# A change to a kernel

A Trainium2 kernel in raw Bass. Each change is traced through the code before it is run; then its result is given, and at the end why.

## The inputs

From the reference program:

~~~python
kernel_name = 'mk_gnn_preln_d4_gnn_r32_3cae65'
~~~

The reference program's inputs, by name, type and shape:

~~~text
x: float32 [3125, 128]
src: int32 [50000]
dst: int32 [50000]
edge_attr_64: float32 [50000, 64]
edge_weight: float32 [50000]
L0_gnn_fc_w: float32 [128, 128]
L0_gnn_fc_b: float32 [128]
L0_gnn_conv_w: float32 [2, 128, 128]
L0_gnn_conv_b: float32 [2, 128]
L0_gnn_bn_gamma: float32 [3, 128]
L0_gnn_bn_beta: float32 [3, 128]
L1_gnn_W_node: float32 [128, 128]
L1_gnn_W_edge: float32 [128, 64]
L1_gnn_a: float32 [4, 96]
L2_gnn_Wq: float32 [128, 128]
L2_gnn_bq: float32 [128]
L2_gnn_Wk: float32 [128, 128]
L2_gnn_bk: float32 [128]
L2_gnn_Wv: float32 [128, 128]
L2_gnn_bv: float32 [128]
L2_gnn_Wo: float32 [128, 128]
L2_gnn_bo: float32 [128]
L3_gnn_Wt: float32 [2, 128, 128]
L3_gnn_bt: float32 [2, 128]
L3_gnn_Wg: float32 [2, 128]
L3_gnn_bg: float32 [2]
~~~

## The kernel

This version passes the check below. Parts that the changes do not touch are left out, as marked.

~~~python
import concourse.bass as bass
from concourse import mybir
from contextlib import ExitStack
F32 = mybir.dt.float32
# ... lines 5 to 10 stand in the diff
P = 128
D = 128
N = 3125
E = 50000
NB = (N + P - 1) // P
NP = NB * P
TAIL = N - (NB - 1) * P
LANES = 125
COLS = E // LANES
BATCH = 16
BATCHES = COLS // BATCH
KEYS = 32
# ... lines 23 to 29 stand in the diff
ITERS = GROUPS // RING
LONG = 8
REC = 8
# ... lines 33 to 50 stand in the diff
PASSES = ["sum", "sum", "part", "part", "block", "block"]
HEADS = {2: 4, 3: H}
WIDTH = {0: D, 1: D, 2: D + 4, 3: 2 * D, 4: D, 5: D}
DEEP = 8
SW = {k: D + HEADS[k] for k in HEADS}
WW = {2: D + 8, 3: D + 2 * H + 1}
def groups_before(k, kinds):
# ... lines 58 to 67 stand in the diff
    yield 0
    with eng.Fori(1, n, 1) as i:
        yield i
def rounds(eng, n):
    yield 0
    with eng.Fori(1, n - 1, 1) as i:
        yield i
    yield n - 1
def eights(eng, peeled):
    for g in range(LONG * peeled):
        yield g, g % LONG, g // LONG
    with eng.Fori(peeled, GROUPS // LONG, 1) as i:
        for u in range(LONG):
            yield LONG * i + u, u, i
    for g in range(GROUPS // LONG * LONG, GROUPS):
# ... lines 83 to 94 stand in the diff
    return [(PACKS_A_GROUP * (g - FIRST_PACK) + r, r) for r in range(PACKS_A_GROUP if g >= FIRST_PACK else 0)]
def pairs(eng):
    for p in range(4):
        yield p, p, 0
    with eng.Fori(1, PAIRS // 4, 1) as i:
# ... lines 100 to 104 left out
    (step, count) = ap.ap[-1]
# ... lines 106 to 108 left out
def there(g, before=GROUPS):
    return not isinstance(g, int) or 0 <= g < before
def gnn_kernel(nc, x, src, dst, edge_attr, edge_weight, fc_w, fc_b, conv_w, conv_b, bn_gamma, bn_beta,
               W_node, W_edge, a_vec, Wq, bq, Wk, bk, Wv, bv, Wo, bo, Wt, bt, Wg, bg, out):
    ctx = ExitStack()
    with ctx:
        def sb(name, shape, dt=F32):
            return ctx.enter_context(nc.sbuf_tensor(name, shape, dt))
        def sem(name):
            return ctx.enter_context(nc.semaphore(name))
        rec_dram = nc.dram_tensor("rec_dram", (P * TILES + (P - LANES) * COLS, REC), F32).ap()
# ... lines 120 to 129 stand in the diff
        ident = sb("ident", [P, P])
        tri = sb("tri", [P, P])
# ... lines 132 to 134 left out
        pool2 = sb("pool2", [P, 13104])
        rows = pool2[:, 0:RING * G * D].rearrange("p (a t f) -> p a t f", a=RING, t=G)
        OH = pool2[:, RING * G * D:2 * RING * G * D].rearrange("p (a t n) -> p a t n", a=RING, t=G)
        FT = pool2[:, 13104 - NP:13104]
        arena = sb("arena", [P, 3 * NB * D + NB * 8 + 2 * TILES * H])
        big = arena[:, 0:3 * NB * D + NB * 8]
        ZT = big[:, 0:NP]
        HT = big[:, NP:2 * NP]
# ... lines 143 to 174 left out
        recS = sb("recS", [P, TILES, REC])
        S = arena[:, 3 * NB * D + NB * 8:3 * NB * D + NB * 8 + TILES * H]
        recU = S[:, :].rearrange("p (t r) -> p t r", r=REC)
        key = sb("key", [P, TILES])
        blk_i = sb("blk_i", [P, TILES], I32)
        MT = arena[:, 3 * NB * D + NB * 8 + TILES * H:3 * NB * D + NB * 8 + 2 * TILES * H]
# ... lines 181 to 194 left out
        tot = sb("tot", [P, NB])
        within = sb("within", [P, NB])
        of_block = sb("of_block", [P, 4])
        of_block_i = sb("of_block_i", [P, 1], I32)
        tcount = sb("tcount", [P, 4, NB])
# ... lines 200 to 231 left out
        last = sb("last", [P, TILES])
# ... lines 233 to 238 left out
        rtab = arena[:, DEEP * G * WIDTH[2]:DEEP * G * WIDTH[2] + (PAIRS + 1) * SLOTS * 4]
        def by_slot(ap):
            return ap.rearrange("p (h t) -> p t h", t=SLOTS)
        sg16 = sb("sg16", [P, 2, 2 * G, H])
        full = sb("full", [P, P])
# ... lines 244 to 249 stand in the diff
        COUNTED = G * (P + NB)
        counts = [pool2[0:LANES, COUNTED // 2 * i:COUNTED // 2 * (i + 1)].bitcast(BF16) for i in range(12)]
# ... lines 252 to 254 left out
        ohd = pool2[0:LANES, 0:COLS * KEYS // 2].bitcast(BF16).rearrange("p (c k) -> p c k", k=KEYS)
# ... lines 256 to 263 left out
        SMALL0 = 13104 - NP + 4 * COLS
        later = pool2[0:LANES, SMALL0:SMALL0 + 500].bitcast(BF16).rearrange("p (a e) -> p a e", e=LANES)
        picked = pool2[0:LANES, SMALL0 + 500:SMALL0 + 500 + BATCH * NB].rearrange("p (t s) -> p t s", s=NB)
        behind = pool2[0:LANES, SMALL0 + 900:SMALL0 + 900 + BATCH]
        looked = pool2[0:LANES, SMALL0 + 916:SMALL0 + 916 + BATCH]
        counted = [big[:, LOOK0 + 400 * i:LOOK0 + 400 * (i + 1)].rearrange("p (q j s) -> p q j s", q=4, j=4) for i in range(2)]
        quarter = pool2[:, SMALL0 + 1508:SMALL0 + 1512]
        identb = pool2[:, SMALL0 + 932:SMALL0 + 932 + P // 2].bitcast(BF16)
        same_key = pool2[:, SMALL0 + 996:SMALL0 + 996 + P]
# ... lines 273 to 304 stand in the diff
        rows8 = [rows[:, i] for i in range(RING)]
        rows8 += [ACC[:, G * D * i:G * D * (i + 1)].rearrange("p (t f) -> p t f", t=G) for i in range(3)]
# ... lines 307 to 330 left out
        s_pre = sem("s_pre")
# ... lines 332 to 389 left out
        s_itemrow = sem("s_itemrow")
        s_itemv = sem("s_itemv")
        s_itemp = sem("s_itemp")
        s_itemc = sem("s_itemc")
        s_kept_items = [sem(f"s_kept_items{i}") for i in range(PACKS_A_GROUP)]
        s_cast = sem("s_cast")
# ... lines 396 to 398 left out
        s_part = sem("s_part")
# ... lines 400 to 402 left out
        s_bite = s_dstb
# ... lines 404 to 441 left out
        s_dve = sem("s_dve")
# ... lines 443 to 481 left out
        def _(sp):
# ... lines 483 to 495 left out
            sp.dma_start(rec_rows, recS[:, :, :].rearrange("p t r -> p (t r)")).then_inc(s_recinit, 16)
# ... lines 497 to 505 left out
            for k, v in enumerate([bq, bk, bv]):
                sp.dma_start(bqkv[:, k, :], v.rearrange("(o f) -> o f", o=1).broadcast_to([P, D])).then_inc(s_load_w, 16)
            sp.dma_start(bgb[:, :], bg.rearrange("(o f) -> o f", o=1).broadcast_to([P, 2])).then_inc(s_load_w, 16)
            TABS = {0: TAB[:, :, 0:D], 1: TAB[:, :, 0:D], 2: TAB[:, :, 0:D + 4],
                    3: QKV[:, :, D:3 * D]}
            def store(to, of, landed, c, n):
                if n == 4:
                    sp.dma_start(to[c * 4 * P:(c + 1) * 4 * P, :].rearrange("(b p) f -> p b f", p=P), of[:, 4 * c:4 * c + 4, :]).then_inc(landed, 16)
                else:
# ... lines 515 to 525 stand in the diff
                store(tab_dram[0], TABS[0], s_stored[0], c, n)
            for r in range(3):
                sp.wait_ge(s_scat[r], 16 * G * ((COLS // G - 1 - r) // 3 + 1))
            sp.dma_start(recU[:, 0:EARLY, :].rearrange("p t r -> p (t r)"), rec_rows[:, 0:EARLY * REC]).then_inc(s_recf, 16)
            sp.dma_start(recU[:, EARLY:TILES, :].rearrange("p t r -> p (t r)"), rec_rows[:, EARLY * REC:TILES * REC]).then_inc(s_recl, 16)
            for k in range(1, 4):
                for c, n in T_CH:
                    if k == 3:
                        sp.wait_ge(s_kv, 2 * c + (n + 1) // 2)
                    else:
# ... lines 536 to 542 stand in the diff
                    sp.dma_start(tiles[0:3 * P, :].rearrange("(c p) e -> p c e", p=P), dTb[:, 0:3, :]).then_inc(s_dst, 16)
                    sp.dma_start(tiles[3 * P:TILES, :], dTb[0:TILES - 3 * P, 3, :]).then_inc(s_dst, 16)
                    sp.wait_ge(s_dst, 32)
                    for b in range(PACKS):
                        sp.wait_ge(s_itemc, C_PICKS + 2 * (b + 1))
                        sp.dma_start(items_dram[:, PACK * P * b:PACK * P * (b + 1)], packed[b % PACKS_A_GROUP]).then_inc(s_kept_items[b % PACKS_A_GROUP], 16)
                if k in HEADS:
                    n0 = groups_before(k, ("part",))
                    for g in range(GROUPS):
                        if n0 or g >= 4:
                            sp.wait_ge(s_sq, n0 + g - 3)
                        sp.dma_start(dstb[:, g % 4, :, :].rearrange("p t n -> p (t n)"),
                                     dst_dram[g:g + 1, :].broadcast_to([P, G * P])).then_inc(s_dstb[g % 4], 16)
            for b in range(PACKS_A_GROUP):
                sp.wait_ge(s_kept_items[b], 16 * ((PACKS - 1 - b) // PACKS_A_GROUP + 1))
# ... lines 558 to 568 stand in the diff
            sp.wait_ge(s_out, 16 * CHUNKS)
            for k in range(4):
                sp.wait_ge(s_stored[k], 16 * CHUNKS)
        @block.gpsimd
        def _(pool):
            nc.gpsimd.iota(iota_i[:, :], pattern=[[1, 512]], base=0, channel_multiplier=0).then_inc(s_iota, 1)
            nc.gpsimd.iota(lane_i[:, :], pattern=[[0, 1]], base=0, channel_multiplier=1).then_inc(s_iota, 1)
            nc.gpsimd.iota(key_i[:, :], pattern=[[1, P]], base=P, channel_multiplier=-1).then_inc(s_iota, 1)
            nc.gpsimd.memset(rec_all[:, :, :], 0.0).then_inc(s_recbase, 1)
            nc.gpsimd.memset(recS[:, :, :], 0.0).then_inc(s_recz, 1)
            pool.wait_ge(s_recz, 1)
            nc.gpsimd.memset(recS[:, :, R_DST], float(P)).then_inc(s_recdef, 1)
# ... lines 581 to 593 left out
            for k in range(4):
# ... lines 595 to 597 left out
                for g in range(GROUPS):
                    if k == 0 and g == EARLY // G:
                        pool.wait_ge(s_idx, 2)
                    if k in HEADS:
                        to, landed = wide[k][:, g % DEEP], s_slot[g % DEEP]
                        if g >= DEEP:
                            pool.wait_ge(s_msg, groups_before(k, ("part",)) + g - DEEP + 1)
                    elif k in IN_PSUM:
                        to, landed = rows8[g % LONG], s_slot[g % LONG]
                        if g >= LONG:
                            pool.wait_ge(s_part, groups_before(k, ("sum",)) + g - LONG + 1)
                    else:
                        to, landed = rows[:, g % RING], s_rows[g % RING]
# ... lines 611 to 617 left out
        def _(act):
            done = [0]
# ... lines 620 to 623 left out
            def link(ins):
                done[0] += 1
                ins.then_inc(s_act, 1)
                act.wait_ge(s_act, done[0])
# ... lines 628 to 644 left out
            def made(stage, bias=None):
                def work(c, n):
                    g = before(stage, c, MADE)
                    act.wait_ge(s_made, g + 1)
                    to, of = ZT[:, c * 512:c * 512 + n * P], made_bank(stage, c)[:, 0:n * P]
# ... lines 650 to 686 left out
            def pair_counts(c):
                act.wait_ge(s_both, c + 1)
                of = bank[4 + c % 4][:, :].rearrange("p (g k) -> p g k", k=P)
                for j in range(4):
                    lo, hi = KEYS * j, KEYS * (j + 1)
# ... lines 692 to 711 left out
            def sort_records():
                def keep(g, half):
                    act.wait_ge(s_sorted, g + 1)
                    act.sem_inc(s_gate, 1)
                    nc.scalar.activation(recS[:, bass.ds(G * g, G), :],
                                         bank[2][:, 0:G * REC].rearrange("p (t r) -> p t r", r=REC), ACT.Copy).then_inc(s_perm, 1)
# ... lines 718 to 732 left out
                act.wait_ge(s_perm, GROUPS)
                act.sem_inc(s_recs, 1)
            def item_tables():
                for c in range(4):
                    act.wait_ge(s_itemp, c + 3)
                    if c == 0:
                        act.wait_ge(s_itemv, V_TILES)
                    nc.scalar.activation(turned_fields[0:CHUNK_T, c].rearrange("p a e -> p (a e)"), bank[7][0:CHUNK_T, 0:3 * P], ACT.Copy).then_inc(s_itemc, 1)
# ... lines 741 to 748 stand in the diff
                        act.wait_ge(s_itemp, P_PICKS + 2 * b + part + 1)
                        if part == 0 and not peeled:
                            act.wait_ge(s_kept_items[slot], 16 * i)
                        nc.scalar.activation(packed[slot][:, 512 * part:512 * (part + 1)], bank[7][:, :], ACT.Copy).then_inc(s_itemc, 1)
                act.wait_ge(s_dst, 32)
                for b in range(PACKS_A_GROUP):
# ... lines 755 to 767 left out
            def part_pass(k):
# ... lines 769 to 772 left out
                def transposed(g, half, slot, loads):
                    act.wait_ge(s_dstb[slot], loads)
# ... lines 775 to 802 left out
                def exponents(p):
# ... lines 804 to 809 left out
                    for half in range(2):
# ... lines 811 to 813 left out
                        to = weighed[k][:, half, :, :]
# ... lines 815 to 870 left out
                if k == 2:
                    act.wait_ge(s_kept, PAIRS)
                    for b0 in range(0, NB, G):
                        n = min(G, NB - b0)
                        _, lasts = nc.values_load_multi_w_load_instructions(
# ... lines 876 to 885 left out
            for layer in range(3):
# ... lines 887 to 896 left out
                for c, n in T_CH:
                    to = HT if layer == 0 else FT
# ... lines 899 to 915 left out
        def _(pe):
# ... lines 917 to 958 left out
            def back(stage):
                def work(c, n):
# ... lines 961 to 971 left out
                    of = HT if stage < 3 else ZT
# ... lines 973 to 1094 left out
            for b in range(BATCHES):
                places(b)
                if b + 1 < BATCHES:
                    turned_keys(b + 1)
# ... lines 1099 to 1111 stand in the diff
                    for step in range(4):
                        buf, kind = 4 * r + step, step % 2
# ... lines 1114 to 1139 left out
            def block_regs(g):
                _, vals = nc.values_load_multi_w_load_instructions(
# ... lines 1142 to 1163 left out
            def sum_pass(k):
                if k in IN_PSUM:
                    return long_pass(k)
                for i in steps(pe, ITERS):
                    for q in range(RING):
# ... lines 1169 to 1176 left out
                        last.then_inc(s_part, 1)
# ... lines 1178 to 1181 left out
            def turn_fields(c):
                pe.wait_ge(s_itemv, V_FIELDS)
                if c:
                    pe.wait_ge(s_itemc, c)
                else:
                    pe.wait_ge(s_etab, (PAIRS + 3) // 4)
                for a in range(3):
                    last = nc.tensor.matmul(bank[7][0:CHUNK_T, P * a:P * (1 + a)], fields[:, a, CHUNK_T * c:CHUNK_T * (c + 1)], identw,
                                            start=True, stop=True)
                last.then_inc(s_itemp, 1)
# ... lines 1192 to 1205 stand in the diff
                    pe.wait_ge(s_itemv, V_TILES + 2 * b + 2)
                pe.wait_ge(s_itemc, C_PICKS + 2 * b + part)
                for j in range(4):
                    lo, hi = P * (4 * part + j), P * (4 * part + j + 1)
                    last = nc.tensor.matmul(bank[7][:, P * j:P * (j + 1)], onehots[slot][0][:, lo:hi], onehots[slot][1][:, lo:hi],
                                            start=True, stop=True)
                last.then_inc(s_itemp, 1)
# ... lines 1213 to 1220 left out
            def long_pass(k):
                edge_columns()
                clear_sums(k)
                for g, slot, i in eights(pe, 2):
                    vals = block_regs(g)
                    pe.wait_ge(s_ohw, G * (GROUPS + g + 1))
                    pe.wait_ge(s_slot[slot], long_loads(slot, i))
# ... lines 1228 to 1237 left out
                    last.then_inc(s_part, 1)
# ... lines 1239 to 1250 left out
            def turn_sums(c, n):
                pe.wait_ge(s_weighted, before(7, c, SUMS) + 1)
                if c >= 2:
                    pe.wait_ge(s_nodes, c - 1)
# ... lines 1255 to 1278 stand in the diff
                n0 = groups_before(k, ("part",))
                p0 = n0 // 2
                ww = WW[k]
                def fetch(g, half):
                    vals = block_regs(g)
# ... lines 1284 to 1367 left out
        def _(dve):
            done = [0]
            asked = [0]
            v = nc.vector
            def link(ins):
                done[0] += 1
                ins.then_inc(s_dve, 1)
                dve.wait_ge(s_dve, done[0])
            def queued(ins):
                done[0] += 1
                ins.then_inc(s_dve, 1)
# ... lines 1379 to 1488 left out
            with dve.Fori(0, NB, 1) as b:
                v.scalar_tensor_tensor(tblk[:, :], iota[:, 0:TILES], tcount[:, 1, bass.ds(b, 1)], tblk[:, :],
                                       ALU.is_ge, ALU.add).then_inc(s_masked, 1)
# ... lines 1492 to 1497 left out
            link(v.tensor_scalar(mreset[:, 0:PAIRS * SLOTS].rearrange("p (a t) -> p a t", t=SLOTS)[:, :, 1:SLOTS],
                                 key[:, :].rearrange("p (a t) -> p a t", t=2 * G), -BIG, None, ALU.mult))
            link(v.tensor_scalar(stat[:, 0, :], tcount[:, 1, :], -1.0, 0.0, ALU.add, ALU.max))
            link(v.tensor_copy(tlast_i[:, :], stat[:, 0, :]))
            link(v.tensor_single_scalar(tlast_i[:, :], tlast_i[:, :], 4, ALU.arith_shift_right))
# ... lines 1503 to 1552 stand in the diff
            for i in rounds(dve, COLS // G // 10):
                for r in range(5):
                    if there(i - 1):
                        dve.wait_ge(s_hmm, 5 * i + r - 4)
                    for both in range(2):
                        g = 10 * i + 2 * r + both
                        for kind, (blk, loc) in enumerate(((e_blk[:, :], rec[:, :, R_DST]), (e_sblk[:, :], e_sloc[:, :]))):
                            buf = 4 * r + 2 * both + kind
                            v.tensor_tensor(ohlo[buf], counting.unsqueeze(1).to_broadcast([LANES, G, P]),
                                            loc[:, bass.ds(G * g, G)].unsqueeze(2).to_broadcast([LANES, G, P]), ALU.is_equal).then_inc(s_hoh, 1)
                            v.tensor_tensor(ohhi[buf], counting[:, 0:NB].unsqueeze(1).to_broadcast([LANES, G, NB]),
                                            blk[:, bass.ds(G * g, G)].unsqueeze(2).to_broadcast([LANES, G, NB]), ALU.is_equal).then_inc(s_hoh, 1)
# ... lines 1565 to 1579 left out
            def norm_stats(c, n, half=HALF):
                for b in range(4 * c, 4 * c + n):
                    queued(v.bn_stats(lnst[:, b, :], X[:, b, :]))
                dve.wait_ge(s_dve, done[0])
# ... lines 1584 to 1609 left out
            def add_to_x(stage):
                def work(c, n):
                    of = turned_back(stage, c, n)
# ... lines 1613 to 1626 left out
            def table_by_degree(stage):
                def work(c, n):
                    of = turned_back(stage, c, n)
# ... lines 1630 to 1640 left out
            def head_table(c, n):
                of = turned_back(3, c, n)
# ... lines 1643 to 1652 left out
            def gated_table(stage):
                def work(c, n):
                    of = turned_back(stage, c, n)
# ... lines 1656 to 1681 left out
            def block_regs(g, n=G):
                _, vals = nc.values_load_multi_w_load_instructions(
# ... lines 1684 to 1708 left out
            def edge_columns():
# ... lines 1710 to 1716 left out
                dve.wait_ge(s_dve, done[0])
# ... lines 1718 to 1728 left out
            def item_fields():
# ... lines 1730 to 1733 left out
                link(v.tensor_single_scalar(field_i, src_i, P - 1, ALU.bitwise_and))
                link(v.tensor_copy(fields[:, 0, :], field_i))
                link(v.tensor_single_scalar(field_i, src_i, 7, ALU.arith_shift_right))
                link(v.tensor_copy(fields[:, 1, :], field_i))
                link(v.tensor_scalar(fields[:, 1, :], fields[:, 1, :], float(P), None, ALU.mult))
# ... lines 1739 to 1744 stand in the diff
                                    ALU.add, ALU.is_equal).then_inc(s_itemv, 1)
            def item_onehots(b, slot):
                dve.wait_ge(s_itemp, P_PICKS + 2 * (b - 3) + 2)
                for e in range(2):
                    v.tensor_tensor(onehots[slot][e].rearrange("p (w n a) -> p w n a", w=PACK, a=2),
                                    iotab.rearrange("p (n a) -> p n a", a=2).unsqueeze(1).to_broadcast([P, PACK, P // 2, 2]),
                                    ends[e][:, bass.ds(PACK * b, PACK), :].unsqueeze(2).to_broadcast([P, PACK, P // 2, 2]),
                                    ALU.is_equal).then_inc(s_itemv, 1)
            def long_pass(k):
                parts = groups_before(k, ("sum",))
                def prepare(g, slot):
                    if there(g - LONG):
                        dve.wait_ge(s_part, parts + g - LONG + 1)
                    for j in range(G):
                        one = recS[:, bass.ds(G * g + j, 1), :].rearrange("p t r -> p (t r)")
                        v.tensor_scalar(OH8[slot][:, j, :], iota[:, 0:P], one[:, R_DST:R_DST + 1], one[:, R_W:R_W + 1],
                                        ALU.is_equal, ALU.mult).then_inc(s_ohw, 1)
                dve.wait_ge(s_dve, done[0])
                dve.sem_inc(s_free, 1)
                for g, slot, i in eights(dve, 2):
                    early = isinstance(g, int) and g < FIRST_PACK
                    if early:
# ... lines 1767 to 1769 left out
                        elif g == 1:
                            edge_columns()
                        elif g == 2:
# ... lines 1773 to 1780 stand in the diff
                            dve.wait_ge(s_itemc, C_PICKS)
                    elif there(g + 1):
                        prepare(g + 1, (slot + 1) % LONG)
                    for b, at in packs(g, slot, i):
                        if there(b, PACKS):
                            item_onehots(b, at)
                dve.wait_ge(s_dst, 32)
                for b in range(PACKS_A_GROUP):
# ... lines 1789 to 1803 stand in the diff
                def prepare(g, q):
                    if there(g - RING):
                        dve.wait_ge(s_part, g - RING + 1)
                    for j in range(G):
                        one = recU[:, bass.ds(G * g + j, 1), :].rearrange("p t r -> p (t r)")
                        v.tensor_scalar(OH[:, q % RING, j, :], iota_p, one[:, R_DST:R_DST + 1], one[:, R_W:R_W + 1],
                                        ALU.is_equal, ALU.mult).then_inc(s_ohw, 1)
# ... lines 1811 to 1825 left out
                for i in rounds(dve, ITERS):
                    for q in range(RING):
                        g = RING * i + q
                        vals = block_regs(g)
# ... lines 1830 to 1835 left out
                        dve.wait_ge(s_part, g + 1)
# ... lines 1837 to 1846 left out
            def part_pass(k):
# ... lines 1848 to 1852 left out
                def score_rows(p, i, u, half):
                    g = 2 * p + half
                    slot = 2 * u + half
# ... lines 1856 to 1898 left out
                def below_maximum(p, sl):
# ... lines 1900 to 1904 left out
                    found = bank[3][:, 0:P].rearrange("p (t h) -> p t h", h=H)[:, :, 0:heads]
                    v.tensor_tensor(sm16[:, :, 0:heads], sg16[:, sl, :, 0:heads], found, ALU.subtract).then_inc(s_sub, 1)
                def marked_maxima(p):
                    found = bank[3][:, 0:P].rearrange("p (t h) -> p t h", h=H)[:, :, 0:heads]
# ... lines 1909 to 1919 left out
                def reference_tops(p, which):
                    n = p0 + p
                    size = SLOTS * heads
                    found = sums[k][:, which, :, sw:sw + heads]
# ... lines 1924 to 2205 left out
~~~

## The check

Each version is built for the chip and then run in the instruction-level simulator with its race detector on. The run must end, and the outputs must be finite and agree with the reference within bounds. A version can fail by a data race, a semaphore race, a deadlock, NaN or inf, wrong values, a read of memory that it has not written, or a refusal by the build. The simulator fills memory that was never written with NaN and refuses most reads of bytes that still belong to an earlier tile. The race detector takes semaphore waits and drains, with what follows from them, as order. Queue order serves between TensorE's matmuls and transposes, except in the row-tile case below; on another engine it does not order a compute instruction's write after an earlier compute instruction's read, whatever the distance. It also counts as data races, when nothing orders them, two engines on one PSUM bank and 32-partition quadrant, reads included; two matmuls from different row tiles of one tiling mode into one bank and quadrant; and two Pool instructions in which different Q7 cores both read or both write the same 16 partitions, the cores being counted from each operand's start partition. A wait on an engine's compute instruction covers its earlier compute instructions. Most reads of SBUF or PSUM bytes last written under another tensor's name are refused, padding included.

## Change 1, to the kernel above

~~~diff
--- before.py
+++ after.py
@@ -5,6 +5,7 @@
 BF16 = mybir.dt.bfloat16
 I32 = mybir.dt.int32
 U32 = mybir.dt.uint32
+U8 = mybir.dt.uint8
 ALU = mybir.AluOpType
 ACT = mybir.ActivationFunctionType
 AX = mybir.AxisListType.X
@@ -23,7 +24,12 @@
 EARLY = 64
 TILES = (E // P + NB + 15) // 16 * 16
 G = 8
+FIRSTS = 640
+PACK = 8
 PAIRS = TILES // (2 * G)
+ITEMS = FIRSTS + TILES
+PACKS = ITEMS // PACK
+CHUNK_T = TILES // 4
 GROUPS = TILES // G
 SLOTS = 2 * G + 1
 RING = 4
@@ -33,18 +39,14 @@
 R_SRC, R_DST, R_W, R_E = 0, 1, 2, 4
 H = 8
 AW = D + H
-ITEMS = 1024
-PACK = 8
-PACKS = ITEMS // PACK
 PACKS_A_GROUP = 3
-FIRST_PACK = 9
-BITE = 8
-BITES = ITEMS // BITE
-CHUNK_T = TILES // 4
+FIRST_PACK = 8
+HELD = 6
 V_FIELDS, V_TILES = 3, 7
 P_FIELDS, P_PICKS = 6, 10
 C_FIELDS, C_PICKS = 4, 8
-ROWS_THERE = 65
+ROWS_THERE = 96
+FAR = 4096.0
 BIG = 1.0e30
 EPS = 1e-5
 F_MAX = 3.4028234e38
@@ -58,10 +60,12 @@
     return sum(GROUPS for q in PASSES[:k] if q in kinds)
 def deep_rows(k, g):
     return 16 * G * (sum((GROUPS - 1 - g % DEEP) // DEEP + 1 for q in range(1, k)) + 1)
-def bite_loads(k, i):
-    return row_loads(4, -4) + 16 * (BITES // LONG * (k - 4) + i + 1)
+def bite_loads(k, n):
+    pair = n // 2
+    a_pass = 32 * ((PACKS // 2 - 1 - pair % 4) // 4 + 1)
+    return row_loads(4, -4) + a_pass * (k - 4) + 32 * (pair // 4 + 1)
 def parts_before(k):
-    return groups_before(min(k, 4), ("sum",)) + BITES * max(k - 4, 0)
+    return groups_before(min(k, 4), ("sum",)) + (PACKS + 1) * max(k - 4, 0)
 def row_loads(k, g):
     return 16 * (GROUPS // 4 * sum(1 for q in PASSES[:k] if q == "part") + g // 4 + 1)
 def steps(eng, n):
@@ -83,12 +87,12 @@
         yield g, g % LONG, g // LONG
 def long_loads(slot, i):
     return 16 * G * (i + 1)
-def bites(eng):
-    for u in range(LONG):
-        yield u, u, 0
-    with eng.Fori(1, BITES // LONG, 1) as i:
-        for u in range(LONG):
-            yield LONG * i + u, u, i
+def bites():
+    firsts = FIRSTS // PACK
+    order = []
+    for q in range(GROUPS):
+        order += list(range(firsts * q // GROUPS, firsts * (q + 1) // GROUPS)) + [firsts + q]
+    return enumerate(order)
 def packs(g, u, i):
     if not isinstance(g, int):
         return [(PACKS_A_GROUP * (LONG * i + u - FIRST_PACK) + r, r) for r in range(PACKS_A_GROUP)]
@@ -120,10 +124,10 @@
         rec_rows = rec_dram[0:P * TILES, :].rearrange("(p t) r -> p (t r)", p=P)
         dst_dram = nc.dram_tensor("dst_dram", (GROUPS, G * P), BF16).ap()
         tab_dram = [nc.dram_tensor(f"tab{k}_dram", (N, WIDTH[k]), F32).ap() for k in range(4)]
-        items_dram = nc.dram_tensor("items_dram", (P, ITEMS * P), BF16).ap()
-        tile_dram = nc.dram_tensor("tile_dram", (1, ITEMS), F32).ap()
-        behind_dram = nc.dram_tensor("behind_dram", (1, ITEMS), BF16).ap()
-        where_dram = nc.dram_tensor("where_dram", (1, 2 * ITEMS), I32).ap()
+        items_dram = nc.dram_tensor("items_dram", (P, ITEMS * P), U8).ap()
+        tile_dram = nc.dram_tensor("tile_dram", (1, FIRSTS), F32).ap()
+        behind_dram = nc.dram_tensor("behind_dram", (1, FIRSTS), BF16).ap()
+        where_dram = nc.dram_tensor("where_dram", (1, 2 * TILES), I32).ap()
         lane_i = sb("lane_i", [P, 1], I32)
         iota = sb("iota", [P, 512])
         lane = sb("lane", [P, 1])
@@ -244,6 +248,7 @@
         fwd = sb("fwd", [P, P])
         sm = sb("sm", [P, G, H])
         sm16 = sb("sm16", [P, 2 * G, H])
+        later_behind = sb("later_behind", [P, TILES], BF16)
         identw = fwd[:, 0:P // 2].bitcast(BF16)
         iotab = fwd[:, P // 2:P].bitcast(BF16)
         onesw = full[:, 0:P // 2].bitcast(BF16)
@@ -273,32 +278,33 @@
         same_before = pool2[:, SMALL0 + 1124:SMALL0 + 1124 + P]
         key_before = pool2[:, SMALL0 + 1252:SMALL0 + 1252 + P]
         key_i = pool2[:, SMALL0 + 1380:SMALL0 + 1380 + P].bitcast(I32)
-        reached = pool2[:, 0:7 * ITEMS // 2].bitcast(BF16).rearrange("p (i w) -> p i w", i=7)
-        item_tile = pool2[0:1, 7344:7344 + ITEMS]
-        item_behind = pool2[0:3, 7344 + ITEMS:7344 + 3 * ITEMS // 2].bitcast(BF16)
-        item_where = pool2[0:3, 7344 + 3 * ITEMS // 2:7344 + 5 * ITEMS // 2].bitcast(I32)
+        within_tile = pool2[:, 0:7 * TILES // 2].bitcast(BF16).rearrange("p (i t) -> p i t", i=7)
+        begun = pool2[:, 7 * TILES // 2:14 * TILES // 2].bitcast(BF16).rearrange("p (i t) -> p i t", i=7)
+        tile_start = pool2[:, 7 * TILES:8 * TILES]
+        first_tile = pool2[0:NB, 7344:7344 + NB]
+        first_behind = pool2[0:NB, 7370:7383].bitcast(BF16)[:, 0:NB]
+        pad_tile = pool2[0:1, 7384:7384 + FIRSTS - NB * NB]
+        pad_behind = pool2[0:1, 7400:7408].bitcast(BF16)[:, 0:FIRSTS - NB * NB]
+        later_block = pool2[0:1, 7408:7408 + TILES].bitcast(I32)
         bucket4 = pool2[:, SMALL0:SMALL0 + 4 * 28].rearrange("p (a s) -> p a s", a=4)
         span = pool2[:, SMALL0 + 112:SMALL0 + 162].rearrange("p (a s) -> p a s", a=2)
-        span_i = pool2[:, SMALL0 + 162:SMALL0 + 212].bitcast(I32).rearrange("p (a s) -> p a s", a=2)
-        count = pool2[:, SMALL0 + 212:SMALL0 + 237]
-        running = pool2[:, SMALL0 + 237:SMALL0 + 262]
+        span_i = pool2[:, SMALL0 + 162:SMALL0 + 187].bitcast(I32)
         full_ = pool2[:, SMALL0 + 262:SMALL0 + 287]
-        dlane = pool2[:, SMALL0 + 287:SMALL0 + 289]
-        dlane_i = pool2[:, SMALL0 + 289:SMALL0 + 290].bitcast(I32)
-        quart = pool2[:, SMALL0 + 290:SMALL0 + 318].rearrange("p (a i) -> p a i", a=4)
-        weigh3 = pool2[:, SMALL0 + 318:SMALL0 + 340].bitcast(BF16)[:, 0:21].rearrange("p (i a) -> p i a", a=3)
-        chosen = ZT[:, 0:4 * ITEMS // 2].bitcast(BF16).rearrange("p (c w) -> p c w", c=4)
-        tile_of = ZT[:, 2 * ITEMS:3 * ITEMS]
-        turned_fields = ZT[:, 2 * ITEMS:2 * ITEMS + 6 * P].bitcast(BF16).rearrange("p (c a e) -> p c a e", c=4, a=3)
-        fields = MT[:, 1280:1280 + 3 * TILES // 2].bitcast(BF16).rearrange("p (a t) -> p a t", a=3)
-        field_i = MT[:, 1280 + 3 * TILES // 2:1280 + 5 * TILES // 2].bitcast(I32)
-        ends = [MT[:, 1280 + ITEMS * i:1280 + ITEMS * (i + 1)].bitcast(BF16).rearrange("p (w a) -> p w a", a=2) for i in range(2)]
-        behind_row = pool2[0:1, 9216:9216 + ITEMS // 2].bitcast(BF16)
+        none_ = pool2[:, SMALL0 + 287:SMALL0 + 287 + NB]
+        quart = pool2[:, SMALL0 + 320:SMALL0 + 348].rearrange("p (a i) -> p a i", a=4)
+        weigh2 = pool2[:, SMALL0 + 348:SMALL0 + 356].bitcast(BF16)[:, 0:14].rearrange("p (i a) -> p i a", a=2)
+        chosen = ZT[:, 0:4 * FIRSTS // 2].bitcast(BF16).rearrange("p (c w) -> p c w", c=4)
+        tile_of = ZT[:, 2048:2048 + FIRSTS]
+        turned_fields = ZT[:, 2048:2048 + 6 * P].bitcast(BF16).rearrange("p (c a e) -> p c a e", c=4, a=3)
+        fields = MT[:, 1216:1216 + 3 * TILES // 2].bitcast(BF16).rearrange("p (a t) -> p a t", a=3)
+        field_i = MT[:, 1216 + 3 * TILES // 2:1216 + 5 * TILES // 2].bitcast(I32)
+        ends = [MT[:, 1216 + ITEMS * i:1216 + ITEMS * (i + 1)].bitcast(BF16).rearrange("p (w a) -> p w a", a=2) for i in range(2)]
+        behind_row = pool2[0:1, 9216:9216 + FIRSTS // 2].bitcast(BF16)
         onehots = [[ZT[:, PACK * P * b + PACK * P // 2 * e:PACK * P * b + PACK * P // 2 * (e + 1)].bitcast(BF16) for e in range(2)] for b in range(PACKS_A_GROUP)]
-        packed = [FT[:, PACK * P // 2 * b:PACK * P // 2 * (b + 1)].bitcast(BF16) for b in range(PACKS_A_GROUP)]
-        bite16 = [pool2[:, BITE * P // 2 * b:BITE * P // 2 * (b + 1)].bitcast(BF16) for b in range(LONG)]
-        bite32 = [pool2[:, BITE * P * b:BITE * P * (b + 1)] for b in range(4, 8)]
-        where = MT[0:1, 0:2 * ITEMS].bitcast(I32)
+        packed = [FT[:, PACK * P // 4 * b:PACK * P // 4 * (b + 1)].bitcast(U8) for b in range(PACKS_A_GROUP)]
+        bite8 = [pool2[:, PACK * P // 4 * b:PACK * P // 4 * (b + 1)].bitcast(U8) for b in range(LONG)]
+        bite32 = [pool2[:, 2048 + PACK * P * b:2048 + PACK * P * (b + 1)] for b in range(HELD)]
+        where = MT[0:1, 0:2 * TILES].bitcast(I32)
         newblk = sb("newblk", [P, 2, SLOTS * H + 1])
         psum = ctx.enter_context(nc.psum_tensor("psum", [P, 4096], F32))
         bank = [psum[:, 512 * i:512 * (i + 1)] for i in range(8)]
@@ -515,11 +521,13 @@
                     sp.dma_start(to[c * 4 * P:N, :], of[0:TAIL, 4 * c, :]).then_inc(landed, 16)
             assert T_CH[-1] == (CHUNKS - 1, 1)
             sp.wait_ge(s_itemv, 2)
-            sp.dma_start(tile_dram, item_tile).then_inc(s_itemrow, 16)
-            sp.dma_start(behind_dram, item_behind[1:2, :]).then_inc(s_itemrow, 16)
-            for a in range(2):
-                sp.dma_start(where_dram.rearrange("o (n a w) -> o n a w", a=2, w=BITE)[:, :, a, :],
-                             item_where[1 + a:2 + a, :].rearrange("o (n w) -> o n w", w=BITE)).then_inc(s_itemrow, 16)
+            sp.dma_start(tile_dram[:, 0:NB * NB].rearrange("o (d s) -> (o d) s", s=NB), first_tile).then_inc(s_itemrow, 16)
+            sp.dma_start(tile_dram[:, NB * NB:FIRSTS], pad_tile).then_inc(s_itemrow, 16)
+            sp.dma_start(behind_dram[:, 0:NB * NB].rearrange("o (d s) -> (o d) s", s=NB), first_behind).then_inc(s_itemrow, 16)
+            sp.dma_start(behind_dram[:, NB * NB:FIRSTS], pad_behind).then_inc(s_itemrow, 16)
+            for a, of in enumerate((later_block, blk_i[0:1, :])):
+                sp.dma_start(where_dram.rearrange("o (n a w) -> o n a w", a=2, w=G)[:, :, a, :],
+                             of.rearrange("o (n w) -> o n w", w=G)).then_inc(s_itemrow, 16)
             sp.wait_ge(s_itemrow, ROWS_THERE)
             for c, n in T_CH:
                 sp.wait_ge(s_table, c + 1)
@@ -536,7 +544,7 @@
                         sp.wait_ge(s_table, CHUNKS * (k if k < 3 else k - 1) + c + 1)
                     store(tab_dram[k], TABS[k], s_stored[k], c, n)
                 if k == 1:
-                    sp.dma_start(tile_of, tile_dram.broadcast_to([P, ITEMS])).then_inc(s_itemrow, 16)
+                    sp.dma_start(tile_of, tile_dram.broadcast_to([P, FIRSTS])).then_inc(s_itemrow, 16)
                     sp.dma_start(behind_row, behind_dram).then_inc(s_itemrow, 16)
                     sp.wait_ge(s_dTc, 1)
                     tiles = dst_dram.rearrange("g (t e) -> (g t) e", e=P)
@@ -558,11 +566,10 @@
             sp.wait_ge(s_turned, CHUNKS * TURNED[5] + 1)
             sp.dma_start(where, where_dram).then_inc(s_itemrow, 16)
             for k in (4, 5):
-                for n in range(0, BITES, 2):
+                for n, b in bites():
                     if k == 5 or n >= LONG:
-                        sp.wait_ge(s_cast, BITES * (k - 4) + n + 2 - LONG)
-                    at = n % LONG * BITE * P // 2
-                    sp.dma_start(pool2[:, at:at + BITE * P].bitcast(BF16), items_dram[:, BITE * P * n:BITE * P * (n + 2)]).then_inc(s_bite[n // 2 % 4], 16)
+                        sp.wait_ge(s_cast, PACKS * (k - 4) + n + 1 - LONG)
+                    sp.dma_start(bite8[n % LONG], items_dram[:, PACK * P * b:PACK * P * (b + 1)]).then_inc(s_bite[n // 2 % 4], 16)
             for c, n in T_CH:
                 sp.wait_ge(s_table, CHUNKS * (len(PASSES) - 1) + c + 1)
                 store(out, X, s_out, c, n)
@@ -741,8 +748,9 @@
                 for w in range(2):
                     for e in range(2):
                         act.wait_ge(s_itemp, P_FIELDS + 2 * w + e + 1)
-                        nc.scalar.activation(ends[e][:, 512 * w:512 * (w + 1), :],
-                                             bank[7][:, :].unsqueeze(2).to_broadcast([P, 512, 2]), ACT.Copy).then_inc(s_itemc, 1)
+                        lo, hi = 512 * w, min(512 * (w + 1), FIRSTS)
+                        nc.scalar.activation(ends[e][:, lo:hi, :], bank[7][:, 0:hi - lo].unsqueeze(2).to_broadcast([P, hi - lo, 2]),
+                                             ACT.Copy).then_inc(s_itemc, 1)
             def item_counts():
                 def keep(b, slot, i, peeled):
                     for part in range(2):
@@ -1099,13 +1107,11 @@
                 if b + 2 < BATCHES:
                     edge_features(b + 2)
             edge_products(COLS // G - 1, 1)
-            pe.wait_ge(s_itemrow, 1)
-            nc.tensor.matmul(bank[7][:, 510:511], key_before, running[:, NB - 1:NB], start=True, stop=True).then_inc(s_pre, 1)
             pe.wait_ge(s_itemv, 1)
-            for h in range(2):
+            for a, to in enumerate((bank[5][:, 0:TILES], bank[7][0:1, 0:TILES])):
                 for i in range(7):
-                    last = nc.tensor.matmul(bank[5 + 2 * h][0:3, 0:ITEMS // 2], weigh3[:, i, :], reached[:, i, ITEMS // 2 * h:ITEMS // 2 * (h + 1)],
-                                            start=(i == 0), stop=(i == 6))
+                    weights = weigh2[:, i, 0:1].to_broadcast([P, P]) if a == 0 else weigh2[:, i, 1:2]
+                    last = nc.tensor.matmul(to, weights, within_tile[:, i, :], start=(i == 0), stop=(i == 6))
                 last.then_inc(s_itemp, 1)
             for i in rounds(pe, COLS // G // 10):
                 for r in range(5):
@@ -1192,14 +1198,15 @@
             def pick_ends(w):
                 pe.wait_ge(s_itemv, V_TILES)
                 pe.wait_ge(s_itemrow, ROWS_THERE + 32)
+                lo, hi = 512 * w, min(512 * (w + 1), FIRSTS)
                 for e in range(2):
                     pe.wait_ge(s_itemc, C_FIELDS + 2 * w + e)
                     for c in range(4):
                         for a in ((0, 1) if e == 0 else (2,)):
-                            last = nc.tensor.matmul(bank[7][:, :], turned_fields[0:CHUNK_T, c, a, :], chosen[0:CHUNK_T, c, 512 * w:512 * (w + 1)],
+                            last = nc.tensor.matmul(bank[7][:, 0:hi - lo], turned_fields[0:CHUNK_T, c, a, :], chosen[0:CHUNK_T, c, lo:hi],
                                                     start=(c == 0 and a != 1), stop=(e == 1 and c == 3))
                     if e == 0:
-                        last = nc.tensor.matmul(bank[7][:, :], onesw[0:1, :], behind_row[:, 512 * w:512 * (w + 1)], start=False, stop=True)
+                        last = nc.tensor.matmul(bank[7][:, 0:hi - lo], onesw[0:1, :], behind_row[:, lo:hi], start=False, stop=True)
                     last.then_inc(s_itemp, 1)
             def pack_items(b, slot, part):
                 if part == 0:
@@ -1255,24 +1262,28 @@
                 for q in range(n):
                     last = nc.tensor.transpose(bank[(7, 0)[c % 2]][:, q * P:(q + 1) * P], acc3[:, 4 * c + q, 0:D], ident[:, :])
                 last.then_inc(s_itemp, 1)
-            def item_regs(n):
+            def item_regs(q):
                 _, vals = nc.values_load_multi_w_load_instructions(
-                    where[0:1, bass.ds(2 * BITE * n, 2 * BITE)], engines=[pe.engine], min_val=0, max_val=NB - 1,
+                    where[0:1, 2 * G * q:2 * G * (q + 1)], engines=[pe.engine], min_val=0, max_val=NB - 1,
                     skip_runtime_bounds_check_because="the table holds block numbers of at most NB - 1")
                 return vals
             def block_pass(k):
                 table = big[:, 2 * NP:2 * NP + NB * AW]
+                firsts = FIRSTS // PACK
                 clear_sums(k)
                 pe.wait_ge(s_itemrow, ROWS_THERE + 48)
                 pe.wait_ge(s_table, CHUNKS * k)
-                for n, slot, i in bites(pe):
-                    vals = item_regs(n)
-                    pe.wait_ge(s_cast, BITES * (k - 4) + n + 1)
-                    for j in range(BITE):
-                        item = bite32[slot % 4][:, P * j:P * (j + 1)]
-                        of = table[:, bass.ds(vals[j] * AW, D)]
-                        last = nc.tensor.matmul(psum[:, bass.ds(vals[BITE + j] * P, P)], item, of,
-                                                start=False, stop=False)
+                for n, b in bites():
+                    vals = item_regs(b - firsts) if b >= firsts else None
+                    pe.wait_ge(s_cast, PACKS * (k - 4) + n + 1)
+                    for j in range(PACK):
+                        item, w = bite32[n % HELD][:, P * j:P * (j + 1)], PACK * b + j
+                        if vals:
+                            last = nc.tensor.matmul(psum[:, bass.ds(vals[G + j] * P, P)], item, table[:, bass.ds(vals[j] * AW, D)],
+                                                    start=False, stop=False)
+                        elif j == 0 or w < NB * NB:
+                            d, of = min(w, NB * NB - 1) // NB, min(w, NB * NB - 1) % NB
+                            last = nc.tensor.matmul(psum[:, d * P:(d + 1) * P], item, table[:, of * AW:of * AW + D], start=False, stop=False)
                     last.then_inc(s_part, 1)
                 close_sums().then_inc(s_part, 1)
             def part_pass(k):
@@ -1503,50 +1514,39 @@
             link(v.tensor_copy(stat[:, 1, :], tlast_i[:, :]))
             link(v.tensor_scalar(stat[:, 1, :], stat[:, 1, :], float(4 * SLOTS - 2 * G), 1.0, ALU.mult, ALU.add))
             link(v.tensor_tensor(tlast_i[:, :], stat[:, 0, :], stat[:, 1, :], ALU.add))
-            link(v.memset(bucket4, 0.0))
-            link(v.tensor_tensor_scan(span[:, 0, :], tcount[:, 3, :], tot[:, :], 0.0, ALU.add, ALU.add))
-            link(v.tensor_scalar(span[:, 1, :], span[:, 0, :], of_block[:, 2:3], None, ALU.add))
-            link(v.scalar_tensor_tensor(span[:, 0, :], span[:, 1, :], 1.0, tot[:, :], ALU.add, ALU.subtract))
-            link(v.tensor_copy(span_i, span))
+            link(v.memset(bucket4, BIG))
+            link(v.tensor_tensor_scan(span[:, 1, :], tcount[:, 3, :], tot[:, :], 0.0, ALU.add, ALU.add))
+            link(v.tensor_scalar(span[:, 1, :], span[:, 1, :], of_block[:, 2:3], 1.0, ALU.add, ALU.add))
+            link(v.tensor_tensor(span[:, 0, :], span[:, 1, :], tot[:, :], ALU.subtract))
+            link(v.tensor_scalar(full_, tot[:, :], 0.0, None, ALU.is_gt))
+            link(v.tensor_copy(span_i, span[:, 0, :]))
             link(v.tensor_single_scalar(span_i, span_i, 7, ALU.arith_shift_right))
-            link(v.tensor_copy(span, span_i))
-            link(v.tensor_scalar(full_, tot[:, :], 0.0, None, ALU.is_gt))
-            link(v.tensor_tensor(count, span[:, 1, :], span[:, 0, :], ALU.subtract))
-            link(v.scalar_tensor_tensor(count, count, 1.0, full_, ALU.add, ALU.mult))
-            link(v.tensor_tensor_scan(running, tcount[:, 3, :], count, 0.0, ALU.add, ALU.add))
-            dve.sem_inc(s_itemrow, 1)
-            link(v.tensor_scalar(of_block[:, 3:4], of_block[:, 2:3], 1.0 / P, 1.0 / P, ALU.mult, ALU.add))
-            link(v.tensor_tensor(of_block[:, 3:4], of_block[:, 3:4], of_block[:, 1:2], ALU.add))
-            link(v.tensor_tensor(bucket4[:, 1, 0:NB - 1], span[:, 0, 1:NB], span[:, 0, 0:NB - 1], ALU.subtract))
-            link(v.tensor_tensor(bucket4[:, 1, NB - 1:NB], of_block[:, 3:4], span[:, 0, NB - 1:NB], ALU.subtract))
-            link(v.tensor_tensor(bucket4[:, 1, 0:NB], bucket4[:, 1, 0:NB], count, ALU.subtract))
-            link(v.tensor_single_scalar(dlane_i, lane_i[:, :], KEYS - 1, ALU.bitwise_and))
-            link(v.tensor_copy(dlane[:, 0:1], dlane_i))
-            link(v.tensor_scalar(dlane[:, 1:2], dlane[:, 0:1], float(NB), None, ALU.is_lt))
-            link(v.memset(bucket4[:, 2, 0:NB - 1], 1.0))
-            link(v.tensor_scalar(bucket4[:, 2, NB - 1:NB], dlane[:, 0:1], float(NB - 1), float(NB), ALU.is_equal, ALU.mult))
-            link(v.tensor_scalar(bucket4[:, 2, NB - 1:NB], bucket4[:, 2, NB - 1:NB], float(1 - NB), None, ALU.add))
-            link(v.memset(bucket4[:, 3, NB - 1:NB], 1.0))
-            link(v.tensor_scalar(bucket4[:, 1:4, :], bucket4[:, 1:4, :], dlane[:, 1:2], None, ALU.mult))
-            dve.wait_ge(s_pre, 4)
-            link(v.tensor_scalar(bucket4[:, 0, 0:NB], running, bank[7][:, 510:511], None, ALU.add))
+            link(v.tensor_copy(none_, span_i))
+            link(v.scalar_tensor_tensor(none_, none_, 1.0, full_, ALU.add, ALU.mult))
+            link(v.tensor_scalar(first_tile, none_[0:NB, :], -1.0, None, ALU.add))
+            link(v.tensor_scalar(none_, full_, -1.0, -FAR, ALU.add, ALU.mult))
+            link(v.scalar_tensor_tensor(first_behind, iota[0:NB, 0:NB], -float(P), none_[0:NB, :], ALU.mult, ALU.subtract))
+            link(v.memset(pad_tile, -1.0))
+            link(v.memset(pad_behind, -FAR))
+            for a in range(2):
+                link(v.scalar_tensor_tensor(bucket4[:, a, 0:NB], none_, FAR, span[:, a, :], ALU.mult, ALU.add))
+            link(v.tensor_scalar(bucket4[:, 2, :], iota[:, 0:28], -float(P), FAR, ALU.mult, ALU.add))
+            link(v.tensor_copy(bucket4[:, 3, :], iota[:, 0:28]))
             by_lane = bucket4.rearrange("p a (i j) -> p a i j", j=4)
             for j in range(4):
                 link(v.tensor_copy(quart[KEYS * j:KEYS * (j + 1), :, :], by_lane[KEYS * j:KEYS * (j + 1), :, :, j]))
-            link(v.tensor_copy(weigh3, quart[:, 1:4, :].rearrange("p a i -> p i a")))
-            for h in range(2):
-                for i in range(7):
-                    queued(v.tensor_scalar(reached[:, i, ITEMS // 2 * h:ITEMS // 2 * (h + 1)], iota[:, 0:ITEMS // 2], float(ITEMS // 2 * h),
-                                           quart[:, 0, i:i + 1], ALU.add, ALU.is_ge))
+            link(v.tensor_copy(weigh2, quart[:, 2:4, :].rearrange("p a i -> p i a")))
+            link(v.tensor_scalar(tile_start, iota[:, 0:TILES], float(P), None, ALU.mult))
+            for i in range(7):
+                queued(v.tensor_scalar(begun[:, i, :], tile_start, quart[:, 0, i:i + 1], None, ALU.is_gt))
+            for i in range(7):
+                dve.wait_ge(s_dve, done[0] - 6)
+                queued(v.scalar_tensor_tensor(within_tile[:, i, :], tile_start, quart[:, 1, i:i + 1], begun[:, i, :], ALU.is_lt, ALU.mult))
             dve.wait_ge(s_dve, done[0])
             dve.sem_inc(s_itemv, 1)
-            for h in range(2):
-                lo, hi = ITEMS // 2 * h, ITEMS // 2 * (h + 1)
-                found = bank[5 + 2 * h]
-                dve.wait_ge(s_itemp, h + 1)
-                link(v.scalar_tensor_tensor(item_tile[:, lo:hi], iota[0:1, 0:ITEMS // 2], float(lo), found[0:1, 0:ITEMS // 2], ALU.add, ALU.add))
-                link(v.tensor_scalar(item_behind[:, lo:hi], found[0:3, 0:ITEMS // 2], -float(P), None, ALU.mult))
-                link(v.tensor_scalar(item_where[:, lo:hi], found[0:3, 0:ITEMS // 2], float(NB - 1), None, ALU.min))
+            dve.wait_ge(s_itemp, 2)
+            link(v.tensor_scalar(later_behind[:, :], bank[5][:, 0:TILES], -FAR, None, ALU.add))
+            link(v.tensor_copy(later_block, bank[7][0:1, 0:TILES]))
             dve.sem_inc(s_itemv, 1)
             counting = bank[5][0:LANES, 0:P]
             link(v.tensor_copy(counting, iota[0:LANES, 0:P]))
@@ -1739,6 +1739,9 @@
                 link(v.tensor_copy(fields[:, 2, :], recS[:, :, R_DST]))
                 dve.sem_inc(s_itemv, 1)
             def item_tiles():
+                link(v.tensor_tensor(ends[0][:, FIRSTS:ITEMS, :], recS[:, :, R_SRC].unsqueeze(2).to_broadcast([P, TILES, 2]),
+                                     later_behind[:, :].unsqueeze(2).to_broadcast([P, TILES, 2]), ALU.add))
+                link(v.tensor_copy(ends[1][:, FIRSTS:ITEMS, :], recS[:, :, R_DST].unsqueeze(2).to_broadcast([P, TILES, 2])))
                 dve.wait_ge(s_itemrow, ROWS_THERE + 32)
                 for c in range(4):
                     v.tensor_scalar(chosen[0:CHUNK_T, c, :], tile_of[0:CHUNK_T, :], -float(CHUNK_T * c), lane[0:CHUNK_T, 0:1],
@@ -1773,8 +1776,8 @@
                             edge_lasts()
                             item_fields()
                             item_tiles()
-                        elif 4 <= g < 4 + (PAIRS + 7) // 8:
-                            for c in range(2 * g - 8, min(2 * g - 6, (PAIRS + 3) // 4)):
+                        elif 3 <= g < 3 + (PAIRS + 7) // 8:
+                            for c in range(2 * g - 6, min(2 * g - 4, (PAIRS + 3) // 4)):
                                 edge_steps(c)
                         elif g == FIRST_PACK - 1:
                             prepare(g + 1, (slot + 1) % LONG)
@@ -1789,15 +1792,17 @@
                     dve.wait_ge(s_kept_items[b], 16 * ((PACKS - 1 - b) // PACKS_A_GROUP + 1))
                 dve.wait_ge(s_part, parts + GROUPS)
             def block_pass(k):
-                parts = parts_before(k) + k - 4
+                parts = parts_before(k)
                 dve.wait_ge(s_dve, done[0])
                 dve.sem_inc(s_free, 1)
-                for n, slot, i in bites(dve):
-                    dve.wait_ge(s_bite[slot // 2], bite_loads(k, i))
-                    if k == 5 or there(n - 4):
-                        dve.wait_ge(s_part, parts + n - 3 if there(n - 4) else parts + n - 4)
-                    v.tensor_copy(bite32[slot % 4], bite16[slot]).then_inc(s_cast, 1)
-                dve.wait_ge(s_part, parts + BITES + 1)
+                for n, _ in bites():
+                    dve.wait_ge(s_bite[n // 2 % 4], bite_loads(k, n))
+                    if n >= HELD:
+                        dve.wait_ge(s_part, parts + n - HELD + 1)
+                    elif k == 5:
+                        dve.wait_ge(s_part, parts + n - HELD)
+                    v.tensor_copy(bite32[n % HELD], bite8[n % LONG]).then_inc(s_cast, 1)
+                dve.wait_ge(s_part, parts + PACKS + 1)
             def sum_pass(k, weighted):
                 if k in IN_PSUM:
                     return long_pass(k)
~~~

### Trace

1. The diff, in order.
 - Constants: FIRSTS=640, ITEMS=640+416=1056, PACKS=132, FIRST_PACK=8, HELD=6, ROWS_THERE=96, FAR=4096.
 - Counting helpers: `bite_loads`, `parts_before`, `bites`.
 - DRAM: `items_dram` becomes U8; the tile, behind and where tables change size.
 - SBUF: new `later_behind`; new pool2, ZT and MT views, `bite8`, `bite32`.
 - SP: six table DMAs on `s_itemrow`, one DMA per bite.
 - ACT: `ends` copies end at column 640.
 - PE: the `s_pre` matmul goes; banks 5 and 7 take `weigh2` products; `pick_ends`, `item_regs` and `block_pass` change.
 - DVE: bucket arithmetic, `item_tiles`, the early schedule, `block_pass`.

2. Sizes. NB=25, TILES=416, GROUPS=52, PAIRS=26, NP=3200. Packs start at group 8, so 44*3=132=PACKS. In MT, `ends` ends at 1216+2112=3328=TILES*H, exactly. `chosen` is ZT[0:1280], `tile_of` ZT[2048:2688], `onehots` 3072 of 3200. `bite8` takes pool2[0:2048] and `bite32` 2048+6*1024=8192, below FT at 9904. `behind_row` ends at 9536. `later_behind` adds 832 bytes; the SBUF total cannot be formed from the printed lines.

3. Are the buckets computed correctly? The old `span[:,1]` was the last position; the new one adds 1.0, so it is an exclusive end, and `span[:,0]` = end - tot is the start. `first_tile` = (start>>7 + 1)*full - 1, which is -1 for an empty bucket. `none_` then becomes (full-1)*(-4096), so 4096 when empty and 0 otherwise. `bucket4[:,a]` adds none_*4096 = 2^24, far above the last tile start (53120), so empty buckets never begin. Columns 25 to 27 hold BIG. With the old `dlane` mask gone, lanes d of 25 to 31 rest on tot being 0 there; destination blocks reach only 24.

4. Does each edge land in exactly one item? `begun` is tile_start > start, and `within_tile` adds tile_start < end. A bucket starting exactly at a tile start is only a "first". At most one bucket crosses a tile start, so the two sums give FAR-128s and s, or 0 and 0. `later_behind` is then -128s or -4096; 3124-4096 is negative, so no one-hot matches. -4096-128s is a multiple of 128 up to 56*128, exact in BF16. Values above 256 may round, but never into 0..127. A tile's count is at most 128, so U8 holds it. The arithmetic is sound.

5. DVE queueing. After seven `begun` writes, done=D+7; the wait `done[0] - 6` gives D+1 for i=0 and D+7 for i=6, so `begun[i]` is complete each time. `tile_start` (pool2[2912:3328]) is linked and disjoint from `begun` (1456:2912).

6. The removed `dve.wait_ge(s_pre, 4)`. It also placed the old `reached` writes behind PE's last `edge_products`. Can `within_tile` now overtake a PE read of pool2[0:3328], where `ohd` lies? The passing code already did `memset(bucket4, 0.0)` before that wait, at SMALL0..+112, on top of `later`. Whatever ordered the earlier uses of `later` therefore came earlier; whether it also covers the `ohd` reads is not shown. The operands of `edge_products` are left out, so this stays a residual risk. `first_tile` and its neighbours start at 7344, above `ohd` (6400) and above the twelve `counts` buffers (12*612=7344).

7. The new matmuls. The stationary operand has free step 0 over [P,P] for bank 5 and is [P,1] for bank 7, and the moving one is BF16 of 416 columns; each output fits one bank. Both wait for `s_itemv` 1. DVE waits for `s_itemp` 2 before reading banks 5 and 7, and links before `counting` overwrites bank 5. Two increments here and four from `turn_fields` keep P_FIELDS=6. The next writes over `within_tile`, by `ohlo`, follow that same wait.

8. `s_itemrow`. Six DMAs give 96=ROWS_THERE; the old 65 included the removed DVE increment. `tile_of` and `behind_row` bring +32, `where` +48, matching the waiters. `first_tile` covers 625 entries and `pad_tile` 15, so all 640 are written. Dtypes agree on both sides of each DMA (F32, BF16, I32), as HWDGE needs, since the Trainium skill on DMA gives casting to GpSimd alone.

9. `ends` against `fields`. `fields` is MT[1216:1840], still awaiting PE. `item_tiles` writes `ends[0]` from 1216+640=1856, beyond it, and over `field_i` (1840:2256), whose DVE uses are linked. `ends[1]` gets 2912:3328. ACT fills 0:512 and 512:640, so all 1056 items are written. Might `edge_steps`, now after this write, use those columns as scratch? Its body is left out; `fields` already had to survive it.

10. Early schedule. `edge_steps` runs at g=3..6 with c=0,1 / 2,3 / 4,5 / 6, all seven. Then g=7 prepares 8 and waits `s_itemc` 8. `turn_fields(0)` needs `s_etab` 7, reached at g=6, so no cycle shows. Preparing groups 0..7 lies in hidden lines.

11. Bites. Order: q=0 gives pack 0 then 80; in total 80+52=132. SP waits `s_cast` n-7, so slot n-8 has been read. `bite_loads`: base 416; pairs per semaphore 17,17,16,16 sum to 66. For n=0 the wait is 416+32, both DMAs of the pair. DMA n=8 on the same semaphore starts only after cast 0, hence after that value was reached. For n=131: pair 65, semaphore 1, 416+32*17, its last pair in pass 4. Pass 5 adds a_pass=544 on semaphores 0 and 1, and 512 on 2 and 3.

12. `s_part`. DVE at n=6 waits parts+1, PE's item 0; at n=131, parts+126, item 125. Pass 5 starts at parts 104+133, the extra one being `close_sums`; its n=0 waits parts-6=104+127, item 126, which used slot 0. PE waits `s_cast` n+1. In pass 4 `bite32` now covers 2048:4096; DVE gets there only after a DMA that follows SP's `s_turned` wait.

13. `block_pass` indices. For q, vals[0:8] are source blocks and vals[8:16] destination blocks, matching `later_block`, `blk_i` and a=0,1. Pack 78 issues only w=624; pack 79 issues j=0 clamped to (24,24), whose item is zero since pad_tile=-1 and pad_behind=-4096. Outputs end at column 3200, inside bank 6.

14. Weighing. Counts, shapes and values agree throughout. The riskiest new access is the `begun`/`within_tile` write without the `s_pre` wait. Behind it stand scratch in the unseen `edge_steps` and SBUF space. A pass is expected; if it fails, a data race is the likeliest form.

Verdict before the run: it passes the check (chance of passing: 69 in 100).

### Result

The version failed with a data race.

~~~text
RaceCondition: Single-core race (core 0)
WRITE(pool2) without proper synchronization with prior op WRITE(pool2) that updates s_dstb0 to 944, but this WRITE only waited on s_dstb0 >= 928. Both are SDMA packets (numbered per (queue, engine) ring, over the whole run, in the order their producers registered them): prior is packets on HWDGE queue of SP (qSPDynamicHW) engines 0,1,2,3,4,5,6,7,8,9,10,11,12,13,14,15 (#445 on engine 0); current is packets on HWDGE queue of SP (qSPDynamicHW) engines 0,1,2,3,4,5,6,7,8,9,10,11,12,13,14,15 (#449 on engine 0): same ring (engine 0), but no packet from #445 up to (not including) #449 carries DMB or W [cut]
Prior Instruction I-893 :  SP DMACopy wait:S[s_cast]>=121 out=[dt.uint8@pool2_set:[[52416, 128], [1, 1024]]] in=[dt.uint8@items_dram_set+133120:[[135168, 128], [1, 1024]]] queue=qSPDynamicHW mode=Copy oob_is_err=True cce_op=AluOpType.bypass single_packet=False ant_dge_precooked=True  update:S[s_dstb0]+=16
Current Instruction I-901 :  SP DMACopy wait:S[s_cast]>=125 out=[dt.uint8@pool2_set:[[52416, 128], [1, 1024]]] in=[dt.uint8@items_dram_set:[[135168, 128], [1, 1024]]] queue=qSPDynamicHW mode=Copy oob_is_err=True cce_op=AluOpType.bypass single_packet=False ant_dge_precooked=True  update:S[s_dstb0]+=16
~~~

## Trying a fix

The current write, I-901, waits `s_cast` 125 = 132 + 0 + 1 - 8, so it is pass 5, n=0, into `bite8[0]`. The prior write, I-893, waits 121 = 128 + 1 - 8: pass 4, n=128, also `bite8[0]`, and raises `s_dstb0` to 416 + 33*16 = 944. Cast 125 covers only n=124, so the newest wait behind it on that semaphore is pair 60's, 928. The new `sp.wait_ge(s_cast, PACKS * (k - 4) + n + 1 - LONG)` counts eight bites back across the passes, but slots restart with n, and 132 is 4 modulo 8; the old 128 was 0. Slots 0 to 3 need casts 129 to 132. SP must wait there: renumbering slots alone would leave the semaphores restarting. `HELD` divides 132, so `bite32` is free of the slip.

~~~diff
--- before.py
+++ after.py
@@ -569,5 +569,5 @@
                 for n, b in bites():
                     if k == 5 or n >= LONG:
-                        sp.wait_ge(s_cast, PACKS * (k - 4) + n + 1 - LONG)
+                        sp.wait_ge(s_cast, PACKS * (k - 4) + max(n + 1 - LONG, 0))
                     sp.dma_start(bite8[n % LONG], items_dram[:, PACK * P * b:PACK * P * (b + 1)]).then_inc(s_bite[n // 2 % 4], 16)
             for c, n in T_CH:
~~~

The first eight loads of pass 5 now wait for cast 132, after DVE's waits for 960 on the semaphores of pairs 64 and 65; this orders both the slot writes and the new increments. From n=8 on the count is unchanged. Pass 4's casts need nothing of pass 5, so no cycle arises. No space changes. What remains is a fault later in pass 5 or wrong values, which the race stopped from showing. Chance of passing: 86 in 100.

The patched version passed the check.

The passing run confirms that the wait closes the reported race and that no second fault lay behind it for this check; the patched version was not run on a chip. It cures the fault with more order than needed: n=0 waits for 132 where 129 would do. "SP must wait there" is too strong: numbering slots, semaphores and `bite_loads` on across the passes would also serve.

## Why change 1 failed

A later DMA on the same ring may finish its write before an earlier one, so reusing a buffer needs a wait that covers its last load. The message asks for this, and the Trainium skill's DMA page agrees; the slot's last read, here DVE's cast, must be covered as well. Before the change each pass filled the ring a whole number of times. A chip could get wrong values too (not run): pack 0 can replace pack 130 before its cast, or be overwritten by it.

The trace in hindsight. Step 11 went wrong. Its "SP waits `s_cast` n-7, so slot n-8 has been read" holds inside one pass only. The step tried n=8 and n=131, then crossed the boundary with "Pass 5 adds a_pass=544", a count of increments, without asking which slot pass 5 opens with and which bite held it last. Its own total of 132 was enough to find the answer.

Step 12 did check the boundary for `bite32`, where the ring of `HELD` comes out even; the same test on `LONG` was missed. Step 14's "Counts, shapes and values agree throughout" is therefore false as well.

Step 14 named a data race as the likeliest failure, but put it at the removed `s_pre` wait. The patched version still leaves that wait out and passes, so step 6's suspicion was not a fault for this check.

To carry over. When a change alters how many items a pass sends through a ring whose numbering restarts with each pass, take the count modulo every ring and semaphore rotation, and at the pass boundary compare each reused slot's last user with the value actually waited for.
